# Reworked query/key feature map (elu + 1) in the attention phase: ScalarE and VectorE formulation, hand-off semaphores and PSUM bank release

A Trainium2 kernel in raw Bass, reviewed for correctness before it was run.

## The reference

~~~python
import numpy as np
import jax
import jax.numpy as jnp
def _softmax(x, axis=-1):
    return jax.nn.softmax(x, axis=axis)
def _gelu(x):
    return jax.nn.gelu(x, approximate=True)
def _silu(x):
    return jax.nn.silu(x)
def _sigmoid(x):
    return jax.nn.sigmoid(x)
def _layernorm(x, axis=-1, eps=1e-05):
    m = jnp.mean(x, axis=axis, keepdims=True)
    v = jnp.var(x, axis=axis, keepdims=True)
    return (x - m) / jnp.sqrt(v + eps)
def _scatter_add(tgt, idx, src, axis=0):
    return tgt.at[idx].add(src)
def _segment_sum(src, seg, n):
    return jax.ops.segment_sum(src, seg, n)
kernel_name = 'mk_vit_tower_d1_tok_img1024_r4_a1b711'
def setup_inputs(seed: int=0):
    np.random.seed(seed)
    _w = jnp.asarray
    def _rec_inputs():
        import jax
        import jax.numpy as jnp
        _rk = jax.random.key(seed)
        x = -0.000125008 + 0.999885 * jax.random.normal(jax.random.fold_in(_rk, 1), (16, 512, 256, 4), jnp.float32)
        return x
    x = _rec_inputs()
    def _L0_tok_setup():
        import jax, jax.numpy as jnp
        import numpy as np
        key = jax.random.key(seed)
        k1, k2, k3 = jax.random.split(key, 3)
        B, H, I, O, Dp1 = (4, 512, 256, 256, 4)
        x = jax.random.normal(k1, (B, H, I, Dp1), dtype=jnp.float32)
        weight = 0.1 * jax.random.normal(k2, (O, Dp1), dtype=jnp.float32)
        weighted_sum = 0.1 * jax.random.normal(k3, (O, I), dtype=jnp.float32)
        return {'x': x, 'weight': weight, 'weighted_sum': weighted_sum}
    _L0_tok_all = _L0_tok_setup()
    _L0_tok_in = {k: v for k, v in _L0_tok_all.items() if k in ('weight', 'weighted_sum')}
    del _L0_tok_all
    def _L0_attn_setup():
        import jax, jax.numpy as jnp
        import numpy as np
        B, S, D, H, DH, FF = (2, 1024, 256, 16, 64, 1024)
        def _ln(x, g, b):
            m = x.mean(-1, keepdims=True)
            v = ((x - m) ** 2).mean(-1, keepdims=True)
            return (x - m) * jax.lax.rsqrt(v + 1e-05) * g + b
        def _phi(x, proj):
            return jax.nn.elu(x @ proj) + 1.0
        key = jax.random.key(seed)
        ks = jax.random.split(key, 10)
        s = 0.02
        return {'x': jax.random.normal(ks[0], (B, S, D), jnp.float32), 'wq': jax.random.normal(ks[1], (D, H * DH), jnp.float32) * s, 'wk': jax.random.normal(ks[2], (D, H * DH), jnp.float32) * s, 'wv': jax.random.normal(ks[3], (D, H * DH), jnp.float32) * s, 'wo': jax.random.normal(ks[4], (H * DH, D), jnp.float32) * s, 'proj': jax.random.normal(ks[5], (DH, DH), jnp.float32) / np.sqrt(DH).astype(np.float32), 'w1': jax.random.normal(ks[6], (D, FF), jnp.float32) * s, 'b1': jnp.zeros((FF,), jnp.float32), 'w2': jax.random.normal(ks[7], (FF, D), jnp.float32) * s, 'b2': jnp.zeros((D,), jnp.float32), 'g1': jnp.ones((D,), jnp.float32), 'beta1': jnp.zeros((D,), jnp.float32), 'g2': jnp.ones((D,), jnp.float32), 'beta2': jnp.zeros((D,), jnp.float32)}
    _L0_attn_all = _L0_attn_setup()
    _L0_attn_in = {k: v for k, v in _L0_attn_all.items() if k in ('wq', 'wk', 'wv', 'wo', 'proj', 'w1', 'b1', 'w2', 'b2', 'g1', 'beta1', 'g2', 'beta2')}
    del _L0_attn_all
    def _L0_ffn_setup():
        import jax, jax.numpy as jnp
        import numpy as np
        B, S, H = (2, 512, 256)
        E_DYN, E_FIX = (8, 1)
        I_DYN, I_FIX = (128, 512)
        TOP_K = 4
        TOP_P = 0.75
        JITTER_EPS = 0.1
        CAPACITY_FACTOR = 1.25
        MIN_CAPACITY = 4
        def _sparse_mixer(scores):
            T = scores.shape[0]
            rows = jnp.arange(T)
            masked_scores = scores
            mults, sels = ([], [])
            for _ in range(TOP_K):
                thr = jnp.max(masked_scores, axis=-1, keepdims=True)
                sel = jnp.argmax(masked_scores, axis=-1)
                factor = jnp.maximum(jnp.abs(scores), jnp.abs(thr))
                jmask = (thr - scores) / factor > 2.0 * JITTER_EPS
                gates = jax.nn.softmax(jnp.where(jmask, -jnp.inf, masked_scores), axis=-1)
                mult = jnp.take_along_axis(gates, sel[:, None], axis=-1)[:, 0]
                masked_scores = masked_scores.at[rows, sel].set(-jnp.inf)
                mults.append(mult)
                sels.append(sel)
            return (jnp.stack(mults, axis=-1), jnp.stack(sels, axis=-1))
        key = jax.random.key(seed)
        k = jax.random.split(key, 8)
        sc = 0.02
        return {'hidden_states': jax.random.normal(k[0], (B, S, H), jnp.float32), 'gate_w': jax.random.normal(k[1], (E_DYN + E_FIX, H), jnp.float32) * sc, 'dyn_gate_w': jax.random.normal(k[2], (E_DYN, I_DYN, H), jnp.float32) * sc, 'dyn_up_w': jax.random.normal(k[3], (E_DYN, I_DYN, H), jnp.float32) * sc, 'dyn_down_w': jax.random.normal(k[4], (E_DYN, H, I_DYN), jnp.float32) * sc, 'sh_gate_w': jax.random.normal(k[5], (E_FIX, I_FIX, H), jnp.float32) * sc, 'sh_up_w': jax.random.normal(k[6], (E_FIX, I_FIX, H), jnp.float32) * sc, 'sh_down_w': jax.random.normal(k[7], (E_FIX, H, I_FIX), jnp.float32) * sc}
    _L0_ffn_all = _L0_ffn_setup()
    _L0_ffn_in = {k: v for k, v in _L0_ffn_all.items() if k in ('gate_w', 'dyn_gate_w', 'dyn_up_w', 'dyn_down_w', 'sh_gate_w', 'sh_up_w', 'sh_down_w')}
    del _L0_ffn_all
    return {'x': x, 'L0_tok_weight': _L0_tok_in['weight'], 'L0_tok_weighted_sum': _L0_tok_in['weighted_sum'], 'L0_attn_wq': _L0_attn_in['wq'], 'L0_attn_wk': _L0_attn_in['wk'], 'L0_attn_wv': _L0_attn_in['wv'], 'L0_attn_wo': _L0_attn_in['wo'], 'L0_attn_proj': _L0_attn_in['proj'], 'L0_attn_w1': _L0_attn_in['w1'], 'L0_attn_b1': _L0_attn_in['b1'], 'L0_attn_w2': _L0_attn_in['w2'], 'L0_attn_b2': _L0_attn_in['b2'], 'L0_attn_g1': _L0_attn_in['g1'], 'L0_attn_beta1': _L0_attn_in['beta1'], 'L0_attn_g2': _L0_attn_in['g2'], 'L0_attn_beta2': _L0_attn_in['beta2'], 'L0_ffn_gate_w': _L0_ffn_in['gate_w'], 'L0_ffn_dyn_gate_w': _L0_ffn_in['dyn_gate_w'], 'L0_ffn_dyn_up_w': _L0_ffn_in['dyn_up_w'], 'L0_ffn_dyn_down_w': _L0_ffn_in['dyn_down_w'], 'L0_ffn_sh_gate_w': _L0_ffn_in['sh_gate_w'], 'L0_ffn_sh_up_w': _L0_ffn_in['sh_up_w'], 'L0_ffn_sh_down_w': _L0_ffn_in['sh_down_w']}
def reference(x, L0_tok_weight, L0_tok_weighted_sum, L0_attn_wq, L0_attn_wk, L0_attn_wv, L0_attn_wo, L0_attn_proj, L0_attn_w1, L0_attn_b1, L0_attn_w2, L0_attn_b2, L0_attn_g1, L0_attn_beta1, L0_attn_g2, L0_attn_beta2, L0_ffn_gate_w, L0_ffn_dyn_gate_w, L0_ffn_dyn_up_w, L0_ffn_dyn_down_w, L0_ffn_sh_gate_w, L0_ffn_sh_up_w, L0_ffn_sh_down_w):
    import jax
    import jax.numpy as jnp
    def _L0_tok_ref(x, weight, weighted_sum):
        import jax, jax.numpy as jnp
        import numpy as np
        return jnp.einsum('bhid,oi,od->bho', x, weighted_sum, weight)
    def _L0_attn_ref(x, wq, wk, wv, wo, proj, w1, b1, w2, b2, g1, beta1, g2, beta2):
        import jax, jax.numpy as jnp
        import numpy as np
        B, S, D, H, DH, FF = (2, 1024, 256, 16, 64, 1024)
        def _ln(x, g, b):
            m = x.mean(-1, keepdims=True)
            v = ((x - m) ** 2).mean(-1, keepdims=True)
            return (x - m) * jax.lax.rsqrt(v + 1e-05) * g + b
        def _phi(x, proj):
            return jax.nn.elu(x @ proj) + 1.0
        b, s, d = x.shape
        h = _ln(x, g1, beta1)
        q = _phi((h @ wq).reshape(b, s, H, DH), proj)
        k = _phi((h @ wk).reshape(b, s, H, DH), proj)
        v = (h @ wv).reshape(b, s, H, DH)
        qs = jnp.moveaxis(q, 1, 0)
        ks_ = jnp.moveaxis(k, 1, 0)
        vs = jnp.moveaxis(v, 1, 0)
        def step(carry, qkv_t):
            kv, ksum = carry
            q_t, k_t, v_t = qkv_t
            kv = kv + k_t[..., :, None] * v_t[..., None, :]
            ksum = ksum + k_t
            num = jnp.einsum('bhd,bhde->bhe', q_t, kv)
            den = jnp.einsum('bhd,bhd->bh', q_t, ksum) + 1e-06
            return ((kv, ksum), num / den[..., None])
        kv0 = jnp.zeros((b, H, DH, DH), x.dtype)
        ks0 = jnp.zeros((b, H, DH), x.dtype)
        _, outs = jax.lax.scan(step, (kv0, ks0), (qs, ks_, vs))
        attn = jnp.moveaxis(outs, 0, 1).reshape(b, s, H * DH) @ wo
        x = x + attn
        h2 = _ln(x, g2, beta2)
        x = x + (jax.nn.gelu(h2 @ w1 + b1, approximate=False) @ w2 + b2)
        return x
    def _L0_ffn_ref(hidden_states, gate_w, dyn_gate_w, dyn_up_w, dyn_down_w, sh_gate_w, sh_up_w, sh_down_w):
        import jax, jax.numpy as jnp
        import numpy as np
        B, S, H = (2, 512, 256)
        E_DYN, E_FIX = (8, 1)
        I_DYN, I_FIX = (128, 512)
        TOP_K = 4
        TOP_P = 0.75
        JITTER_EPS = 0.1
        CAPACITY_FACTOR = 1.25
        MIN_CAPACITY = 4
        def _sparse_mixer(scores):
            T = scores.shape[0]
            rows = jnp.arange(T)
            masked_scores = scores
            mults, sels = ([], [])
            for _ in range(TOP_K):
                thr = jnp.max(masked_scores, axis=-1, keepdims=True)
                sel = jnp.argmax(masked_scores, axis=-1)
                factor = jnp.maximum(jnp.abs(scores), jnp.abs(thr))
                jmask = (thr - scores) / factor > 2.0 * JITTER_EPS
                gates = jax.nn.softmax(jnp.where(jmask, -jnp.inf, masked_scores), axis=-1)
                mult = jnp.take_along_axis(gates, sel[:, None], axis=-1)[:, 0]
                masked_scores = masked_scores.at[rows, sel].set(-jnp.inf)
                mults.append(mult)
                sels.append(sel)
            return (jnp.stack(mults, axis=-1), jnp.stack(sels, axis=-1))
        Bv, Sv, Hv = hidden_states.shape
        T = Bv * Sv
        x = hidden_states.reshape(T, Hv)
        full_logits = x @ gate_w.T
        dyn_logits = full_logits[:, :E_DYN]
        probs = jax.nn.softmax(dyn_logits, axis=-1)
        sorted_p = jnp.sort(probs, axis=-1)[:, ::-1]
        csum = jnp.cumsum(sorted_p, axis=-1)
        dyn_k = jnp.minimum(jnp.sum(csum < TOP_P, axis=-1) + 1, TOP_K)
        mult, sel = _sparse_mixer(dyn_logits)
        slot_valid = jnp.arange(TOP_K)[None, :] < dyn_k[:, None]
        mult = jnp.where(slot_valid, mult, 0.0)
        rows = jnp.arange(T)
        rw = jnp.zeros((T, E_DYN), x.dtype).at[rows[:, None], sel].add(mult)
        rw = rw / jnp.sum(rw, axis=-1, keepdims=True)
        mask_dyn = (rw > 0).astype(jnp.int32)
        cap = max(int(np.ceil(T / E_DYN * CAPACITY_FACTOR)), MIN_CAPACITY)
        mask_dyn = mask_dyn * (jnp.cumsum(mask_dyn, axis=0) <= cap)
        expert_mask = jnp.concatenate([mask_dyn, jnp.ones((T, E_FIX), jnp.int32)], axis=-1)
        maskf = expert_mask.astype(x.dtype)
        gw = jax.nn.softmax(jnp.where(expert_mask == 0, -jnp.inf, full_logits), axis=-1)
        gd = rw * jnp.sum(gw[:, :E_DYN], axis=-1, keepdims=True)
        global_w = jnp.concatenate([gd, gw[:, E_DYN:]], axis=-1) * maskf
        g = jnp.einsum('th,eih->tei', x, dyn_gate_w)
        u = jnp.einsum('th,eih->tei', x, dyn_up_w)
        y_dyn = jnp.einsum('tei,ehi->teh', jax.nn.silu(g) * u, dyn_down_w)
        out = jnp.einsum('te,teh->th', global_w[:, :E_DYN], y_dyn)
        gs = jnp.einsum('th,fih->tfi', x, sh_gate_w)
        us = jnp.einsum('th,fih->tfi', x, sh_up_w)
        y_sh = jnp.einsum('tfi,fhi->tfh', jax.nn.silu(gs) * us, sh_down_w)
        out = out + jnp.einsum('tf,tfh->th', global_w[:, E_DYN:], y_sh)
        return out.reshape(Bv, Sv, Hv)
    h = _L0_tok_ref(x, L0_tok_weight, L0_tok_weighted_sum)
    h = h + _L0_attn_ref(_layernorm(h, axis=-1), L0_attn_wq, L0_attn_wk, L0_attn_wv, L0_attn_wo, L0_attn_proj, L0_attn_w1, L0_attn_b1, L0_attn_w2, L0_attn_b2, L0_attn_g1, L0_attn_beta1, L0_attn_g2, L0_attn_beta2)
    h = h + _L0_ffn_ref(_layernorm(h, axis=-1), L0_ffn_gate_w, L0_ffn_dyn_gate_w, L0_ffn_dyn_up_w, L0_ffn_dyn_down_w, L0_ffn_sh_gate_w, L0_ffn_sh_up_w, L0_ffn_sh_down_w)
    return h
_drawn_inputs = setup_inputs
def setup_inputs(seed=0):
    import zlib
    import numpy as np
    out = dict(_drawn_inputs(seed))
    spreads = {'L0_attn_b1': (0.0, 0.301),
     'L0_attn_b2': (0.0, 0.1),
     'L0_attn_g1': (1.0, 0.6),
     'L0_attn_beta1': (0.0, 0.627),
     'L0_attn_g2': (1.0, 0.6),
     'L0_attn_beta2': (0.0, 0.8)}
    factors = {'L0_attn_wq': 8.0,
     'L0_attn_wk': 8.0,
     'L0_attn_proj': 8.0,
     'L0_ffn_gate_w': 8.0,
     'L0_ffn_dyn_gate_w': 8.0,
     'L0_ffn_dyn_up_w': 8.0,
     'L0_ffn_dyn_down_w': 8.0,
     'L0_ffn_sh_gate_w': 3.915,
     'L0_ffn_sh_up_w': 3.854,
     'L0_ffn_sh_down_w': 3.865}
    for name, (base, spread) in spreads.items():
        noise = np.random.default_rng([zlib.crc32(name.encode()), seed]).standard_normal(out[name].shape)
        drawn = base * np.exp(spread * noise) if base else spread * noise
        out[name] = jnp.asarray(drawn.astype(out[name].dtype))
    for name, factor in factors.items():
        out[name] = (out[name] * factor).astype(out[name].dtype)
    return out
~~~

## The kernel before

This version passed the check below.

Parts that the change does not touch are left out, as marked.

~~~python
import math
from contextlib import ExitStack
import concourse.bass as bass
from concourse import mybir
F32 = mybir.dt.float32
F16 = mybir.dt.float16
U32 = mybir.dt.uint32
ALU = mybir.AluOpType
ACT = mybir.ActivationFunctionType
AX = mybir.AxisListType
P = 128
T = 512
SEQS = 16
D = 256
DT = D // P
XK = 8
HEADS = 16
DH = 64
QT = HEADS * DH // P
VW = DH + 1
CH = 4
EPS = 1e-5
DEN_EPS = 1e-6
HALF = T // 2
XS = XK // 2
FEATS = 8
QK_GROUPS = 2 * QT * DT // 4
VALS = 4
FEAT_ORDER = (0, 4, 1, 5, 2, 6, 3, 7)
DENSE = ((("f", 0),), (("f", 1), ("f", 2)), (("p", 0), ("f", 3)), (("v", 0), ("v", 1)), (("f", 4),),
         (("f", 5), ("f", 6)), (("f", 7), ("v", 2)), (("v", 3),))
OUT_BANK = 1
TURNS = 6 * CH - 2
EXP_LN_SET = 6
EXP_LN_SET = 6
TOK_SCALE = 256.0
V_SCALE = 64.0
WO_SCALE = 64.0
PHI_DOWN = 16.0
QK_SCALE = 1 / PHI_DOWN
# ... lines 41 to 44 left out
def after(u, n):
    return u[0] + (u[1] + n) // 2, (u[1] + n) % 2
def some(value):
    return type(value) is not int or value > 0
def exp_ln_tables(nc, act):
# ... lines 50 to 60 left out
def attention_phase(nc, io, w1_w, w2_w, mlp_loaded):
    with ExitStack() as ctx:
        def sb(name, shape, dt=F32):
            return ctx.enter_context(nc.sbuf_tensor(name, [P, *shape], dt))
        def sem(name):
            return ctx.enter_context(nc.semaphore(name))
# ... lines 67 to 76 left out
        with ExitStack() as pre:
            def tmp(name, shape, dt=F32):
                return pre.enter_context(nc.sbuf_tensor(name, [P, *shape], dt))
# ... lines 80 to 87 left out
            ps = [pre.enter_context(nc.psum_tensor(f"pre_ps{i}", [P, 512], F32)) for i in range(2)]
            loaded = pre.enter_context(nc.semaphore("w_loaded"))
            made = pre.enter_context(nc.semaphore("const_made"))
            zeroed = pre.enter_context(nc.semaphore("proj_zeroed"))
            tok_mul = pre.enter_context(nc.semaphore("tok_mul"))
            tok_hi = pre.enter_context(nc.semaphore("tok_hi"))
            tok_lo = pre.enter_context(nc.semaphore("tok_lo"))
            qk_mm = pre.enter_context(nc.semaphore("qk_mm"))
            qk_hi = pre.enter_context(nc.semaphore("qk_hi"))
            qk_lo = pre.enter_context(nc.semaphore("qk_lo"))
            vo_hi = pre.enter_context(nc.semaphore("vo_hi"))
            proj_loaded = pre.enter_context(nc.semaphore("proj_loaded"))
            def qk_cols(n):
                return slice(n // DT * 4 * P, (n // DT + 1) * 4 * P)
            with nc.Block() as block:
# ... lines 103 to 136 left out
                def _(act):
                    act.dma_start(wqkT[:, 0:QT, :], io["wqT"].rearrange("(t p) n -> p t n", p=P)).then_inc(proj_loaded, 16)
                    act.dma_start(wqkT[:, QT:2 * QT, :], io["wkT"].rearrange("(t p) n -> p t n", p=P)).then_inc(proj_loaded, 16)
                    for k in range(XK):
# ... lines 141 to 143 left out
                        nc.scalar.activation(qk_h[:, k % DT, qk_cols(k)], ps[k % 2][:, :], ACT.Copy,
                                             scale=QK_SCALE).then_inc(qk_hi, 1)
                    act.wait_ge(loaded, 96)
                    nc.scalar.activation(wv_h[:, :, :], wv_w[:, :, :], ACT.Copy, scale=V_SCALE).then_inc(vo_hi, 1)
                    nc.scalar.activation(wo_h[:, :, :], wo_w[:, :, :], ACT.Copy, scale=WO_SCALE).then_inc(vo_hi, 1)
                @block.vector
                def _(ve):
# ... lines 151 to 183 left out
        nh, nl = sb("nh", [DT, T], F16), sb("nl", [DT, T], F16)
        ez, rz, fz = sb("ez", [2, 2, HALF]), sb("rz", [2, 2, HALF]), sb("fz", [2, 2, HALF])
        qkh, qkl = sb("qkh", [2 * QT, T], F16), sb("qkl", [2 * QT, T], F16)
        vh, vl = sb("vh", [CH, HEADS, VW], F16), sb("vl", [CH, HEADS, VW], F16)
# ... lines 188 to 192 left out
        sh, sl = sb("sh", [4, 4, P], F16), sb("sl", [4, 4, P], F16)
        dn, rd = sb("dn", [2, 4]), sb("rd", [2, 4])
        on = sb("on", [2, 4, DH])
        oh, ol = sb("oh", [2, 4 * DH], F16), sb("ol", [2, 4 * DH], F16)
        ot = sb("ot", [2, QT, T], F16)
        at = sb("at", [DT, HALF])
        def bank(name, dt=F32):
            return ctx.enter_context(nc.psum_tensor(name, [P, 2048 // (4 if dt == F32 else 2)], dt))
        pM = bank("pM")
        pF = [bank("pF0"), bank("pF1")]
        pS = bank("pS")
        pO = [bank("pO0"), bank("pO1")]
        pT = bank("pT", F16)
        pKV = bank("pKV")
        x_loaded = [sem(f"x_loaded{i}") for i in range(XS)]
        xh_ready, xl_ready, tok_done = sem("xh_ready"), sem("xl_ready"), sem("tok_done")
        h_ready, mean_done, xc_ready, sq_ready, var_done = (
            sem("h_ready"), sem("mean_done"), sem("xc_ready"), sem("sq_ready"), sem("var_done"))
        rs_step = sem("rs_step")
        x0_ready, tn_ready, nh_ready, nl_ready = sem("x0_ready"), sem("tn_ready"), sem("nh_ready"), sem("nl_ready")
        h_stored, x0_stored = sem("h_stored"), sem("x0_stored")
        qk_done, e_ready, z_read, f_ready, fh_ready, fl_ready = (
            sem("qk_done"), sem("e_ready"), sem("z_read"), sem("f_ready"), sem("fh_ready"), sem("fl_ready"))
        v_done, vh_ready, vl_ready, v_ones = sem("v_done"), sem("vh_ready"), sem("vl_ready"), sem("v_ones")
        s_done, sm_ready, sh_ready = sem("s_done"), sem("sm_ready"), sem("sh_ready")
        sl_ready = [sem("sl_even"), sem("sl_odd")]
        o_done, dn_ready, rd_ready, on_ready, oh_ready, ol_ready = (
            sem("o_done"), sem("dn_ready"), sem("rd_ready"), sem("on_ready"), sem("oh_ready"), sem("ol_ready"))
        turned, turn_read = sem("turned"), sem("turn_read")
        kv_done, kvt_ready, kva_ready, kvh_ready, kvl_ready = (
            sem("kv_done"), sem("kvt_ready"), sem("kva_ready"), sem("kvh_ready"), sem("kvl_ready"))
        at_done, at_ready, at_stored = sem("at_done"), sem("at_ready"), sem("at_stored")
        NKV = 4 * (CH - 1)
        UNITS = 2 * SEQS
        def quad_heads(q):
            return [8 * (q // 2) + q % 2 + 2 * k for k in range(4)]
        def score_place(h):
            return 2 * (h // 8) + h % 2, (h % 8) // 2
        def key_turn(i, c, part):
            return count(i, TURNS, 6 * c + 2 * part + 1)
        def output_turn(i, c, g):
            return count(i, TURNS, 6 * c + (2, 4, 5, 6)[g] if c < CH - 1 else 6 * c + g + 1)
        def run(engine, steps):
            def step(name, *args):
# ... lines 237 to 404 left out
        def _(pe):
# ... lines 406 to 411 left out
            def mix(u, k):
                if k == 0 and some(units(u, 5, -4)):
                    pe.wait_ge(rs_step, units(u, 5, -4))
                pe.wait_ge(xh_ready, units(u, XS, k + 1))
                pe.wait_ge(xl_ready, units(u, XS, k + 1))
                for t in range(2):
                    for m in range(DT):
                        cols = slice(m * P, (m + 1) * P)
                        mm = three(pM[:, m * HALF:(m + 1) * HALF], tok_h[:, 2 * k + t, cols], tok_l[:, 2 * k + t, cols],
                                   xh[:, k, t, :], xl[:, k, t, :], k == t == m == 0, k == XS - 1 and t == 1)
                mm.then_inc(tok_done, 1)
            def mean(u):
                pe.wait_ge(h_ready, units(u, 1, 1))
                for t in range(DT):
                    mm = pe.matmul(pM[:, 0:HALF], ones[:, :], hT[:, t, :], start=(t == 0), stop=(t == DT - 1))
                mm.then_inc(mean_done, 1)
            def var(u):
                pe.wait_ge(sq_ready, units(u, 1, 1))
                for t in range(DT):
                    mm = pe.matmul(pM[:, 0:HALF], ones[:, :], sq[:, t, :], start=(t == 0), stop=(t == DT - 1))
                mm.then_inc(var_done, 1)
            def bank_free(w, before):
                kind, n, back = before
                if kind == "f" and some(units(w, FEATS, n + 1 - FEATS * back)):
                    pe.wait_ge(f_ready, units(w, FEATS, n + 1 - FEATS * back))
                elif kind == "v" and some(units(w, VALS, n + 1 - VALS * back)):
                    pe.wait_ge(vl_ready, units(w, VALS, n + 1 - VALS * back))
                elif kind == "p":
                    pe.wait_ge(at_ready, units(w, 1, -1))
            def features(w, n, bank_no, before):
                if n == 0:
                    pe.wait_ge(nh_ready, units(w, DT, DT))
                    pe.wait_ge(nl_ready, units(w, DT, DT))
                bank_free(w, before)
                for b in range(2):
                    j = 2 * FEAT_ORDER[n] + b
                    cols = slice(j * P, (j + 1) * P)
                    for t in range(DT):
                        mm = three(pF[bank_no][:, b * HALF:(b + 1) * HALF], qk_h[:, t, cols], qk_l[:, t, cols],
                                   nh[:, t, half(w)], nl[:, t, half(w)], b == t == 0, t == DT - 1)
                mm.then_inc(qk_done, 1)
            def values(w, n, bank_no, before):
                bank_free(w, before)
                c = 2 * w[1] + n // 2
                toks, cols = slice(c * P, (c + 1) * P), slice(n % 2 * T, (n % 2 + 1) * T)
                for t in range(DT):
                    mm = three(pF[bank_no][:, :], nh[:, t, toks], nl[:, t, toks], wv_h[:, t, cols], wv_l[:, t, cols],
                               t == 0, t == DT - 1)
                mm.then_inc(v_done, 1)
            def project(u, before):
                bank_free(after(u, 2 - before[2] * (before[0] == "p")), before)
                pe.wait_ge(turn_read, output_turn(u[0], 2 * u[1] + 1, 3))
                for m in range(DT):
                    cols = slice(m * P, (m + 1) * P)
                    for t in range(QT):
                        mm = three(pF[OUT_BANK][:, m * HALF:(m + 1) * HALF], wo_h[:, t, cols], wo_l[:, t, cols],
                                   ot[:, 0, t, half(u)], ot[:, 1, t, half(u)], m == t == 0, t == QT - 1)
                mm.then_inc(at_done, 1)
            def scores(i, c, q):
                toks = slice(c * P, (c + 1) * P)
                pe.wait_ge(fl_ready, units((i, c // 2), FEATS, 4 if q < 2 else FEATS))
                n = 4 * c + q
                if some(count(i, 16, n)):
                    pe.wait_ge(sm_ready, count(i, 16, n))
                for k, h in enumerate(quad_heads(q)):
# ... lines 477 to 481 left out
            def keys(i, c, part):
                toks = slice(c * P, (c + 1) * P)
                if part == 1:
                    pe.wait_ge(fl_ready, units((i, c // 2), FEATS, FEATS))
                if some(key_turn(i, c, part) - 1):
                    pe.wait_ge(turn_read, key_turn(i, c, part) - 1)
                for half_no, src in enumerate((qkh, qkl)):
# ... lines 489 to 533 left out
            def turn(i, c, g):
                n = 4 * c + g
                if some(output_turn(i, c, g) - 1):
                    pe.wait_ge(turn_read, output_turn(i, c, g) - 1)
                pe.wait_ge(oh_ready, count(i, 16, n + 1))
# ... lines 539 to 547 left out
        def _(act):
            exp_ln_tables(nc, act)
            def split(u, k):
                act.wait_ge(x_loaded[k], units(u, 16, 16))
                if some(units(u, XS, k + 1 - XS)):
                    act.wait_ge(tok_done, units(u, XS, k + 1 - XS))
                nc.scalar.activation(xh[:, k, :, :], xs[:, k, :, :], ACT.Copy).then_inc(xh_ready, 1)
            def h(u):
                act.wait_ge(tok_done, units(u, XS, XS))
                if some(units(u, 1, 0)):
                    act.wait_ge(h_stored, units(u, 16, 0))
                    act.wait_ge(xc_ready, units(u, 1, 0))
                nc.scalar.activation(hT[:, :, :], pM[:, :].rearrange("p (m n) -> p m n", m=DT), ACT.Copy,
                                     scale=1 / TOK_SCALE).then_inc(h_ready, 1)
            def centre(u):
                act.wait_ge(xc_ready, units(u, 1, 1))
                nc.scalar.activation(sq[:, :, :], xc[:, :, :], ACT.Square).then_inc(sq_ready, 1)
            def rstd(u):
                act.wait_ge(var_done, units(u, 1, 1))
                if some(units(u, DT, 0)):
                    act.wait_ge(tn_ready, units(u, DT, 0))
                nc.scalar.activation(lnt[:, :], pM[:, 0:HALF], ACT.Ln, bias=EPS).then_inc(rs_step, 1)
                act.wait_ge(rs_step, units(u, 5, 1))
                nc.scalar.activation(r0[:, :], lnt[:, :], ACT.Exp, scale=-0.5).then_inc(rs_step, 1)
                act.wait_ge(rs_step, units(u, 5, 2))
                nc.scalar.activation(r1[:, :], r0[:, :], ACT.Square).then_inc(rs_step, 1)
                act.wait_ge(rs_step, units(u, 5, 3))
                nc.scalar.activation(lnt[:, :], r1[:, :], ACT.Ln, scale=-EPS, bias=1.0 + EPS).then_inc(rs_step, 1)
                act.wait_ge(rs_step, units(u, 5, 4))
                nc.scalar.activation(r1[:, :], lnt[:, :], ACT.Exp, scale=-0.5).then_inc(rs_step, 1)
            def normed(u):
                if some(units(u, VALS, -VALS)):
                    act.wait_ge(v_done, units(u, VALS, -VALS))
                for m in range(DT):
                    act.wait_ge(tn_ready, units(u, DT, m + 1))
                    nc.scalar.activation(nh[:, m, u[1] * HALF:(u[1] + 1) * HALF], tn[:, m, :], ACT.Identity,
                                         bias=b1[:, m:m + 1]).then_inc(nh_ready, 1)
            def features(w, n, bank_no, before):
                s = n % 2
                act.wait_ge(qk_done, units(w, FEATS, n + 1))
                if some(units(w, FEATS, n - 1)):
                    act.wait_ge(e_ready, units(w, FEATS, n - 1))
                nc.scalar.activation(rz[:, s, :, :], pF[bank_no][:, :].rearrange("p (b n) -> p b n", b=2), ACT.Relu,
                                     scale=-PHI_DOWN).then_inc(z_read, 1)
                act.wait_ge(z_read, units(w, FEATS, n + 1))
                if some(units(w, FEATS, n - 1)):
                    act.wait_ge(f_ready, units(w, FEATS, n - 1))
                nc.scalar.activation(ez[:, s, :, :], rz[:, s, :, :], ACT.Exp, scale=-1.0,
                                     bias=-math.log(PHI_DOWN)).then_inc(e_ready, 1)
            def values(w, n, bank_no, before):
                c, eight = 2 * w[1] + n // 2, n % 2
                act.wait_ge(v_done, units(w, VALS, n + 1))
                nc.scalar.activation(vh[:, c, 8 * eight:8 * eight + 8, 0:DH],
                                     pF[bank_no][:, :].rearrange("p (h e) -> p h e", e=DH), ACT.Copy,
                                     scale=1 / V_SCALE).then_inc(vh_ready, 1)
            def scores_split(i, c, q):
                n = 4 * c + q
                act.wait_ge(sm_ready, count(i, 16, n + 1))
                last = count(i, 16, 4 * (c - 1) + (2 if q < 2 else 4))
                if some(last):
                    act.wait_ge(o_done, last)
                nc.scalar.activation(sh[:, q, :, :], sm[:, n % 2, :, :], ACT.Copy).then_inc(sh_ready, 1)
            def turn(i, c, g):
                act.wait_ge(turned, output_turn(i, c, g))
                if some(units((i, c // 2), 1, -1)):
                    act.wait_ge(at_done, units((i, c // 2), 1, -1))
                nc.scalar.activation(ot[:, :, 2 * g:2 * g + 2, c * P:(c + 1) * P],
                                     pT[:, 0:4 * P].rearrange("p (a f n) -> p a f n", a=2, f=2),
                                     ACT.Copy).then_inc(turn_read, 1)
            def outputs_split(i, c, g):
# ... lines 618 to 623 left out
                else:
                    last = count(i, TURNS, g - 1)
                if some(last):
                    act.wait_ge(turned, last)
                nc.scalar.activation(oh[:, n % 2, :], on[:, n % 2, :, :].rearrange("p a b -> p (a b)"),
# ... lines 629 to 639 left out
        def _(ve):
            def centre(u):
                ve.wait_ge(mean_done, units(u, 1, 1))
                if some(units(u, 1, 0)):
                    ve.wait_ge(sq_ready, units(u, 1, 0))
                    ve.wait_ge(x0_ready, units(u, 1, 0))
# ... lines 646 to 648 left out
            def x0_rows(u):
                ve.wait_ge(rs_step, units(u, 5, 2))
                ve.wait_ge(xc_ready, units(u, 1, 1))
                if some(units(u, 1, 0)):
                    ve.wait_ge(x0_stored, units(u, 16, 0))
                    ve.wait_ge(tn_ready, units(u, DT, 0))
                nc.vector.tensor_tensor(x0[:, :, :], xc[:, :, :], r0[:, :].unsqueeze(1).broadcast_to([P, DT, HALF]),
                                        ALU.mult).then_inc(x0_ready, 1)
            def normed(u):
                ve.wait_ge(rs_step, units(u, 5, 5))
                ve.wait_ge(x0_ready, units(u, 1, 1))
                if some(units(u, DT, 0)):
                    ve.wait_ge(nh_ready, units(u, DT, 0))
                    ve.wait_ge(nl_ready, units(u, DT, 0))
                for m in range(DT):
                    nc.vector.scalar_tensor_tensor(tn[:, m, :], x0[:, m, :], g1[:, m:m + 1], r1[:, :],
                                                   ALU.mult, ALU.mult).then_inc(tn_ready, 1)
                for m in range(DT):
                    cols = slice(u[1] * HALF, (u[1] + 1) * HALF)
                    ve.wait_ge(tn_ready, units(u, DT, m + 1))
                    ve.wait_ge(nh_ready, units(u, DT, m + 1))
                    nc.vector.scalar_tensor_tensor(nl[:, m, cols], tn[:, m, :], b1[:, m:m + 1], nh[:, m, cols],
                                                   ALU.add, ALU.subtract).then_inc(nl_ready, 1)
            def phi(w, n, bank_no):
                s = n % 2
                pair = 2 * FEAT_ORDER[n]
                ve.wait_ge(e_ready, units(w, FEATS, n + 1))
                if some(units(w, FEATS, n - 1)):
                    ve.wait_ge(fl_ready, units(w, FEATS, n - 1))
                nc.vector.scalar_tensor_tensor(fz[:, s, :, :], pF[bank_no][:, :].rearrange("p (b n) -> p b n", b=2), 0.0,
                                               ez[:, s, :, :], ALU.max, ALU.add).then_inc(f_ready, 1)
                ve.wait_ge(f_ready, units(w, FEATS, n + 1))
                nc.vector.tensor_copy(qkh[:, pair:pair + 2, w[1] * HALF:(w[1] + 1) * HALF],
                                      fz[:, s, :, :]).then_inc(fh_ready, 1)
            def values(w, n, bank_no, before):
                c, heads = 2 * w[1] + n // 2, slice(n % 2 * 8, n % 2 * 8 + 8)
                ve.wait_ge(vh_ready, units(w, VALS, n + 1))
                nc.vector.scalar_tensor_tensor(vl[:, c, heads, 0:DH], pF[bank_no][:, :].rearrange("p (h e) -> p h e", e=DH),
                                               1 / V_SCALE, vh[:, c, heads, 0:DH],
                                               ALU.mult, ALU.subtract).then_inc(vl_ready, 1)
            def project_read(u):
                ve.wait_ge(at_done, units(u, 1, 1))
                if some(units(u, 1, 0)):
                    ve.wait_ge(at_stored, units(u, 16, 0))
                nc.vector.tensor_scalar(at[:, :, :], pF[OUT_BANK][:, :].rearrange("p (m n) -> p m n", m=DT), 1 / WO_SCALE, None,
                                        ALU.mult).then_inc(at_ready, 1)
            def scores(i, c, q):
                n = 4 * c + q
                ve.wait_ge(s_done, count(i, 16, n + 1))
                if some(count(i, 16, n - 1)):
                    ve.wait_ge(sh_ready, count(i, 16, n - 1))
                    ve.wait_ge(sl_ready[q % 2], count(i, 8, 2 * c + q // 2))
# ... lines 701 to 708 left out
            def keys(i, c, part):
                ve.wait_ge(turned, key_turn(i, c, part))
                if some(count(i, NKV, 4 * c - 2 + 2 * part)):
                    ve.wait_ge(kv_done, count(i, NKV, 4 * c - 2 + 2 * part))
                nc.vector.tensor_copy(kt[:, :, 4 * part:4 * part + 4, :],
                                      pT[:, :].rearrange("p (a f n) -> p a f n", a=2, f=4)).then_inc(turn_read, 1)
            def outputs(i, c, g):
# ... lines 716 to 718 left out
                ve.wait_ge(o_done, count(i, 16, n + 1))
                nc.vector.tensor_scalar(dn[:, s, :], heads[:, :, DH], DEN_EPS / PHI_DOWN ** 2, None,
                                        ALU.add).then_inc(dn_ready, 1)
                ve.wait_ge(dn_ready, count(i, 16, n + 1))
                nc.vector.reciprocal(rd[:, s, :], dn[:, s, :]).then_inc(rd_ready, 1)
                ve.wait_ge(rd_ready, count(i, 16, n + 1))
                if some(count(i, 16, n - 1)):
                    ve.wait_ge(oh_ready, count(i, 16, n - 1))
                    ve.wait_ge(ol_ready, count(i, 16, n - 1))
# ... lines 728 to 730 left out
            def sums(i, c, g):
# ... lines 732 to 743 left out
                else:
# ... lines 745 to 750 left out
                    nc.vector.tensor_tensor(kvacc[:, pairs, :, :], kvacc[:, pairs, :, :], kvt[:, :, :, :],
                                            ALU.add).then_inc(kva_ready, 1)
            run(ve, dict(centre=centre, x0=x0_rows, normed=normed, phi=phi, values=values, project_read=project_read,
                         scores=scores, scores_split=scores_split, keys=keys, outputs=outputs, sums=sums))
        @block.gpsimd
        def _(gp):
            gp.memset(vh[:, :, :, DH:VW], 1.0).then_inc(v_ones, 1)
            gp.memset(vl[:, :, :, DH:VW], 0.0).then_inc(v_ones, 1)
            def split(u, k):
# ... lines 760 to 762 left out
                nc.gpsimd.tensor_tensor(xl[:, k, :, :], xs[:, k, :, :], xh[:, k, :, :], ALU.subtract).then_inc(xl_ready, 1)
            def phi(w, n, bank_no):
                pair = 2 * FEAT_ORDER[n]
                cols = slice(w[1] * HALF, (w[1] + 1) * HALF)
                gp.wait_ge(fh_ready, units(w, FEATS, n + 1))
                nc.gpsimd.tensor_tensor(qkl[:, pair:pair + 2, cols], fz[:, n % 2, :, :], qkh[:, pair:pair + 2, cols],
                                        ALU.subtract).then_inc(fl_ready, 1)
            def scores_split(i, c, q):
                if q % 2 == 0:
# ... lines 772 to 787 left out
FT = 8
EXPERTS = 8
SLOTS = 1280
TILES = SLOTS // P
TOP = 4
ST = 4
TOKENS = SEQS * T
DUMMIES = P
W1_SCALE = 64.0
W2_SCALE = 64.0
GATE_SCALE = 8.0
SH_SCALE = 16.0
SHD_SCALE = 16.0
FAR = 1.0e6
def mlp_phase(nc, io, w1_w, w2_w, mlp_loaded):
    with ExitStack() as ctx:
        def sb(name, shape, dt=F32):
            return ctx.enter_context(nc.sbuf_tensor(name, [P, *shape], dt))
        def sem(name):
            return ctx.enter_context(nc.semaphore(name))
# ... lines 808 to 833 left out
        with ExitStack() as pre:
            def tmp(name, shape, dt=F32):
                return pre.enter_context(nc.sbuf_tensor(name, [P, *shape], dt))
# ... lines 837 to 839 left out
            loaded = pre.enter_context(nc.semaphore("w2_loaded"))
            split_loaded = [mlp_loaded, mlp_loaded, *(pre.enter_context(nc.semaphore(n)) for n in (
                "sg_loaded", "sd_loaded", "gw_loaded"))]
            hi_ready = pre.enter_context(nc.semaphore("w2_hi"))
            made = pre.enter_context(nc.semaphore("made2"))
            filled = pre.enter_context(nc.semaphore("filled"))
            cleared = pre.enter_context(nc.semaphore("cleared"))
            splits = [(w1_w, w1_h, w1_l, W1_SCALE), (w2_w, w2_h, w2_l, W2_SCALE), (sg_w, sg_h, sg_l, SH_SCALE),
                      (sd_w, sd_h, sd_l, SHD_SCALE), (gw_w, gw_h, gw_l, GATE_SCALE)]
            with nc.Block() as block:
# ... lines 850 to 900 left out
                def _(act):
                    for (w, h, l, scale), arrived, value in zip(splits, split_loaded, (32, 32, 32, 16, 16)):
                        act.wait_ge(arrived, value)
                        nc.scalar.activation(h[:, :, :], w[:, :, :], ACT.Copy, scale=scale).then_inc(hi_ready, 1)
        x1, hb, hx = sb("x1", [DT, T]), sb("hb", [DT, T]), sb("hx", [DT, T])
        xc2, sq2, ln2, rs2, tn2 = sb("xc2", [DT, T]), sb("sq2", [DT, T]), sb("ln2", [T]), sb("rs2", [T]), sb("tn2", [DT, T])
# ... lines 907 to 928 left out
        def bank(name):
            return ctx.enter_context(nc.psum_tensor(name, [P, 512], F32))
# ... lines 931 to 1185 left out
        def _(act):
            def mean2(i):
# ... lines 1188 to 1190 left out
                for m in range(DT):
                    nc.scalar.activation(hb[:, m, :], hb_in[:, m, :], ACT.Identity,
                                         bias=vecs[:, 2, m:m + 1]).then_inc(hb_ready, 1)
            def centre2(i):
                for m in range(DT):
                    act.wait_ge(xc2_ready, count(i, DT, m + 1))
                    nc.scalar.activation(sq2[:, m, :], xc2[:, m, :], ACT.Square).then_inc(sq2_ready, 1)
            def var2(i):
                act.wait_ge(var2_done, count(i, 1, 1))
                if type(i) is int and i < 2:
                    exp_ln_tables(nc, act)
                nc.scalar.activation(ln2[:, :], pA[1][:, :], ACT.Ln, bias=EPS).then_inc(rs2_step, 1)
                act.wait_ge(rs2_step, count(i, 2, 1))
                if not at_start(i):
                    act.wait_ge(tn2_ready, count(i, DT, 0))
                nc.scalar.activation(rs2[:, :], ln2[:, :], ACT.Exp, scale=-0.5).then_inc(rs2_step, 1)
            def shift2(i):
                for m in range(DT):
# ... lines 1209 to 1211 left out
                    nc.scalar.activation(n2h[:, m, :], tn2[:, m, :], ACT.Identity,
                                         bias=vecs[:, 1, m:m + 1]).then_inc(n2h_ready, 1)
            def w1(i, before, js):
                for j in js:
# ... lines 1216 to 1218 left out
                    nc.scalar.activation(gz[:, j % 4, :], pW[j % 2][:, :], ACT.Gelu, scale=1 / W1_SCALE,
                                         bias=b1m[:, j:j + 1]).then_inc(gz_ready, 1)
            def mean3(i, before):
                for m in range(DT):
                    act.wait_ge(xc3_ready, count(i, DT, m + 1))
                    nc.scalar.activation(sq3[:, m, :], xc3[:, m, :], ACT.Square).then_inc(sq3_ready, 1)
            def gate_up(i, after, js):
                for j in js:
                    g = pW[0] if j % 2 == 0 else pA[0]
                    act.wait_ge(gu_done, count(i, 2 * ST, 2 * j + 1))
                    if j >= 2 or not at_start(i):
                        act.wait_ge(az_ready, count(i, ST, j - 1))
                    nc.scalar.activation(sz[:, j % 2, :], g[:, :], ACT.Silu, scale=1 / SH_SCALE).then_inc(sz_ready, 1)
            def rstd3(i):
                exp_ln_tables(nc, act)
                act.wait_ge(var3_done, count(i, 1, 1))
                nc.scalar.activation(ln3[:, :], pL[:, :], ACT.Ln, bias=EPS).then_inc(rs3_step, 1)
                act.wait_ge(rs3_step, count(i, 2, 1))
                if not at_start(i):
                    act.wait_ge(xn_ready, count(i, DT, 0))
                nc.scalar.activation(rs3[:, :], ln3[:, :], ACT.Exp, scale=-0.5).then_inc(rs3_step, 1)
            def logits(i):
                act.wait_ge(lg_done, count(i, 1, 1))
                if not at_start(i):
                    act.wait_ge(routed, count(i, 1, 0))
                nc.scalar.activation(lg[:, :, :], pL[:, 0:CH * (EXPERTS + 1)].rearrange("p (c e) -> p c e", c=CH),
                                     ACT.Copy, scale=1 / GATE_SCALE).then_inc(lg_ready, 1)
                act.wait_ge(route, count(i, ROUTE_STEPS, EXP1_AFTER))
                nc.scalar.activation(few[1][:, :, :], few[0][:, :, :], ACT.Exp).then_inc(route_exp, 1)
            def turn_rows(i, before):
                for half in range(2):
# ... lines 1250 to 1262 left out
            def counts(i):
                exp_ln_tables(nc, act)
                act.wait_ge(route, count(i, ROUTE_STEPS, EXP2_AFTER))
                nc.scalar.activation(e9[:, :, :], ml9[:, :, :], ACT.Exp).then_inc(route_exp, 1)
            def nothing(i, *rest):
                pass
# ... lines 1269 to 1272 left out
        def _(ve):
# ... lines 1274 to 1288 left out
            def shift2(i):
                for m in range(DT):
                    ve.wait_ge(tn2_ready, count(i, DT, m + 1))
                    ve.wait_ge(n2h_ready, count(i, DT, m + 1))
                    nc.vector.scalar_tensor_tensor(n2l[:, m, :], tn2[:, m, :], vecs[:, 1, m:m + 1], n2h[:, m, :],
                                                   ALU.add, ALU.subtract).then_inc(n2l_ready, 1)
            def w1(i, before, js):
                if js[0] == 0 and not at_start(i):
# ... lines 1297 to 1305 left out
            def w2(i, js):
# ... lines 1307 to 1312 left out
                for m in range(DT):
                    nc.vector.scalar_tensor_tensor(hp[:, m, :], pY[m][:, :], 1 / W2_SCALE, hx[:, m, :],
                                                   ALU.mult, ALU.add).then_inc(hp_ready, 1)
            def mean3(i, before):
                ve.wait_ge(mean3_done, count(i, 1, 1))
# ... lines 1318 to 1347 left out
            def down(i):
# ... lines 1349 to 1353 left out
                for c in range(CH):
                    nc.vector.scalar_tensor_tensor(ob[:, c, :], pY[c % 2][:, c // 2 * D:(c // 2 + 1) * D], w8[:, c:c + 1], ht[:, c, :],
                                                   ALU.mult, ALU.add).then_inc(ob_ready, 1)
            def flat(t):
                return t[:, :, :].rearrange("p c e -> p (c e)")
            def routing(i, lo, hi):
                E = EXPERTS
# ... lines 1361 to 1369 left out
                V = nc.vector
# ... lines 1371 to 1460 left out
                if hi == ROUTE_STEPS:
                    V.scalar_tensor_tensor(slot_u[:, :, :], slot_f[:, :, :], -1.0, w_f[:, :, :],
                                           ALU.add, ALU.add).then_inc(routed, 1)
                assert state[0] == ROUTE_STEPS, state
            def logits(i):
# ... lines 1466 to 1476 left out
        def _(gp):
            def rows(i):
# ... lines 1479 to 1484 left out
                for m in range(DT):
                    nc.gpsimd.tensor_tensor(x1[:, m, :], x0b[:, m, :], atb[:, m, :], ALU.add).then_inc(x1_ready, 1)
            def w1(i, before, js):
                for j in (j for j in js if j % 2 == 0):
# ... lines 1489 to 1492 left out
            def sums(i):
# ... lines 1494 to 1497 left out
                for m in range(DT):
                    nc.gpsimd.tensor_tensor(hx[:, m, :], hb[:, m, :], x1[:, m, :], ALU.add).then_inc(hx_ready, 1)
            def gate_up(i, after, js):
                for j in js:
# ... lines 1502 to 1552 left out
ROUTE_STEPS = 54
EXP1_AFTER = 2
MASK_AFTER = 28
EXP2_AFTER = 36
ROUTE_CUTS = (43, 47, 51, ROUTE_STEPS)
DYN_SCALE = 8.0
WCOLS = 2 * DT * P + D
GROUPS = TILES // 2
PG = 2 * GROUPS
PT = 2 * TILES
RING = 10
def routed_phase(nc, io):
    with ExitStack() as ctx:
        def sb(name, shape, dt=F32):
            return ctx.enter_context(nc.sbuf_tensor(name, [P, *shape], dt))
        def sem(name):
            return ctx.enter_context(nc.semaphore(name))
        def bank(name):
            return ctx.enter_context(nc.psum_tensor(name, [P, 512], F32))
# ... lines 1572 to 1594 left out
        PAIRS = EXPERTS // 2
# ... lines 1596 to 1688 left out
        def _(act):
            def split(i, e):
                act.wait_ge(w_in[e], count(i, 16, 16))
                if not at_start(i):
                    act.wait_ge(d_done, count(i, PG, (e - 1) * GROUPS))
                nc.scalar.activation(wh[:, e, :], wf[:, e, :], ACT.Copy, scale=DYN_SCALE).then_inc(wh_ready, 1)
            def silu(i, g):
                act.wait_ge(gu_done, count(i, PG, g + 1))
                if g >= 2 or not at_start(i):
                    act.wait_ge(az_ready, count(i, PG, g - 1))
                nc.scalar.activation(sz[:, g % 2, :], pG[g % 2][:, 0:2 * P], ACT.Silu,
                                     scale=1 / DYN_SCALE).then_inc(sz_ready, 1)
            def weigh(i, g):
                act.wait_ge(d_done, count(i, PG, g + 1))
                if g == 0:
                    act.wait_ge(lw_ready, count(i, 1, 1))
                for b in range(2):
# ... lines 1706 to 1708 left out
                    nc.scalar.activation(yb[:, n % 4, :], pD[g % 2][:, b * D:(b + 1) * D], ACT.Copy,
                                         scale=lw[:, n:n + 1]).then_inc(y_ready, 1)
            def body(i, more):
                for g in range(PG):
# ... lines 1713 to 1765 left out
        def _(gp):
            identity(nc, gp, ident[:, :], made, 0)
            def gather(i, n):
# ... lines 1769 to 1773 left out
                nc.gpsimd.indirect_dma_start(xg[:, n % RING, :], None, io["xrow_dram"],
                                             bass.IndirectOffsetOnAxis(gid[:, n, 0:1], 0)).then_inc(gathered[n % RING], 16)
            def add(i, g):
                for b in range(2):
                    n = 2 * g + b
# ... lines 1779 to 1803 left out
def build(nc, io):
    with ExitStack() as ctx:
        w1_w = ctx.enter_context(nc.sbuf_tensor("w1_w", [P, DT, FT * P], F32))
        w2_w = ctx.enter_context(nc.sbuf_tensor("w2_w", [P, FT, D], F32))
        mlp_loaded = ctx.enter_context(nc.semaphore("mlp_loaded"))
# ... lines 1809 to 1811 left out
def kernel(**inputs):
# ... lines 1813 to 1850 left out
    for name, v in arrays.items():
        launch[f"in_{name}"] = v
        io[name] = nc.dram_tensor(f"in_{name}", list(v.shape), mybir.dt.from_np(v.dtype), kind="ExternalInput").ap()
    io["out"] = nc.dram_tensor("out_rows", [TOKENS + DUMMIES, D], F32, kind="ExternalOutput").ap()
    for name in ("h_dram", "x0_dram", "at_dram"):
        io[name] = nc.dram_tensor(name, [SEQS, DT, P, T], F32, kind="Internal").ap()
    io["xrow_dram"] = nc.dram_tensor("xrow_dram", [TOKENS + DUMMIES, 2 * D], F16, kind="Internal").ap()
    io["list_dram"] = nc.dram_tensor("list_dram", [EXPERTS * SLOTS, 2], U32, kind="Internal").ap()
# ... lines 1859 to 1862 left out
~~~

## The change

The feature map elu(x) + 1, carried at 1/16 scale, is rewritten as min(exp(x), 1) + max(x, 0). ScalarE now makes both terms straight from the PSUM bank, and VectorE combines them from SBUF. The dependent Relu-to-Exp chain on ScalarE goes away, and TensorE may refill the bank after ScalarE's second read instead of waiting for VectorE. `e_ready` is dropped and `z_read` counts two increments per feature step.

~~~diff
--- before.py
+++ after.py
@@ -210,10 +210,10 @@
             sem("h_ready"), sem("mean_done"), sem("xc_ready"), sem("sq_ready"), sem("var_done"))
         rs_step = sem("rs_step")
         x0_ready, tn_ready, nh_ready, nl_ready = sem("x0_ready"), sem("tn_ready"), sem("nh_ready"), sem("nl_ready")
         h_stored, x0_stored = sem("h_stored"), sem("x0_stored")
-        qk_done, e_ready, z_read, f_ready, fh_ready, fl_ready = (
-            sem("qk_done"), sem("e_ready"), sem("z_read"), sem("f_ready"), sem("fh_ready"), sem("fl_ready"))
+        qk_done, z_read, f_ready, fh_ready, fl_ready = (
+            sem("qk_done"), sem("z_read"), sem("f_ready"), sem("fh_ready"), sem("fl_ready"))
         v_done, vh_ready, vl_ready, v_ones = sem("v_done"), sem("vh_ready"), sem("vl_ready"), sem("v_ones")
         s_done, sm_ready, sh_ready = sem("s_done"), sem("sm_ready"), sem("sh_ready")
         sl_ready = [sem("sl_even"), sem("sl_odd")]
         o_done, dn_ready, rd_ready, on_ready, oh_ready, ol_ready = (
@@ -432,9 +432,9 @@
                 mm.then_inc(var_done, 1)
             def bank_free(w, before):
                 kind, n, back = before
                 if kind == "f" and some(units(w, FEATS, n + 1 - FEATS * back)):
-                    pe.wait_ge(f_ready, units(w, FEATS, n + 1 - FEATS * back))
+                    pe.wait_ge(z_read, units(w, 2 * FEATS, 2 * (n + 1 - FEATS * back)))
                 elif kind == "v" and some(units(w, VALS, n + 1 - VALS * back)):
                     pe.wait_ge(vl_ready, units(w, VALS, n + 1 - VALS * back))
                 elif kind == "p":
                     pe.wait_ge(at_ready, units(w, 1, -1))
@@ -585,16 +585,13 @@
             def features(w, n, bank_no, before):
                 s = n % 2
                 act.wait_ge(qk_done, units(w, FEATS, n + 1))
                 if some(units(w, FEATS, n - 1)):
-                    act.wait_ge(e_ready, units(w, FEATS, n - 1))
-                nc.scalar.activation(rz[:, s, :, :], pF[bank_no][:, :].rearrange("p (b n) -> p b n", b=2), ACT.Relu,
-                                     scale=-PHI_DOWN).then_inc(z_read, 1)
-                act.wait_ge(z_read, units(w, FEATS, n + 1))
-                if some(units(w, FEATS, n - 1)):
                     act.wait_ge(f_ready, units(w, FEATS, n - 1))
-                nc.scalar.activation(ez[:, s, :, :], rz[:, s, :, :], ACT.Exp, scale=-1.0,
-                                     bias=-math.log(PHI_DOWN)).then_inc(e_ready, 1)
+                found = pF[bank_no][:, :].rearrange("p (b n) -> p b n", b=2)
+                nc.scalar.activation(ez[:, s, :, :], found, ACT.Exp, scale=PHI_DOWN,
+                                     bias=-math.log(PHI_DOWN)).then_inc(z_read, 1)
+                nc.scalar.activation(rz[:, s, :, :], found, ACT.Relu).then_inc(z_read, 1)
             def values(w, n, bank_no, before):
                 c, eight = 2 * w[1] + n // 2, n % 2
                 act.wait_ge(v_done, units(w, VALS, n + 1))
                 nc.scalar.activation(vh[:, c, 8 * eight:8 * eight + 8, 0:DH],
@@ -671,13 +668,13 @@
                                                    ALU.add, ALU.subtract).then_inc(nl_ready, 1)
             def phi(w, n, bank_no):
                 s = n % 2
                 pair = 2 * FEAT_ORDER[n]
-                ve.wait_ge(e_ready, units(w, FEATS, n + 1))
+                ve.wait_ge(z_read, units(w, 2 * FEATS, 2 * n + 2))
                 if some(units(w, FEATS, n - 1)):
                     ve.wait_ge(fl_ready, units(w, FEATS, n - 1))
-                nc.vector.scalar_tensor_tensor(fz[:, s, :, :], pF[bank_no][:, :].rearrange("p (b n) -> p b n", b=2), 0.0,
-                                               ez[:, s, :, :], ALU.max, ALU.add).then_inc(f_ready, 1)
+                nc.vector.scalar_tensor_tensor(fz[:, s, :, :], ez[:, s, :, :], 1 / PHI_DOWN, rz[:, s, :, :],
+                                               ALU.min, ALU.add).then_inc(f_ready, 1)
                 ve.wait_ge(f_ready, units(w, FEATS, n + 1))
                 nc.vector.tensor_copy(qkh[:, pair:pair + 2, w[1] * HALF:(w[1] + 1) * HALF],
                                       fz[:, s, :, :]).then_inc(fh_ready, 1)
             def values(w, n, bank_no, before):
~~~

## The check

The check is the build for the chip, then a run in the instruction-level simulator with its race detector on. The run must end, and the outputs must be finite and agree with the reference within bounds. The ways it can end:

A. it passes
B. a data race: two accesses to the same memory (SBUF, PSUM or DRAM) that nothing orders, a PSUM bank conflict among them
C. a semaphore race: a wait that different increments can meet, or an increment or clear that is not ordered with a wait and can change what the wait sees
D. deadlock or hang: instructions wait on each other for ever, whether the build finds the cycle, the simulator stops, or the run times out
E. NaN or inf turns up in an output or on the way
F. wrong values: finite, but they differ from the reference by more than the check allows
G. a read of memory that was never written or still holds another tile's data, or an access out of bounds
H. the build refuses the kernel: no space, an operand or instruction that the hardware rules do not allow, or a check of the builder such as low-precision accumulation
I. the chip stops the program with an error

## The review, before the run

**PSUM banks `pF`.** For a feature step the only readers are now the two ScalarE activations on `found`; VectorE no longer reads the bank. TensorE waits with `pe.wait_ge(z_read, units(w, 2 * FEATS, 2 * (n + 1 - FEATS * back)))`. Feature n of unit w ends at 16w + 2n + 2, which is the Relu's increment, and `back` subtracts 16 per unit. That matches. ScalarE completes in order, so this value covers the Exp read too. The "v" and "p" branches of `bank_free` are untouched and still wait on their own readers.

**`z_read` counts.** There are two increments per step, both from ScalarE in program order, and eight steps per unit. VectorE waits for `units(w, 2 * FEATS, 2 * n + 2)`, again the second increment. Over 32 units the count reaches 512, the same as the existing DMA counts such as `at_stored`. No second engine increments it.

**`ez` and `rz` slots (n % 2).** ScalarE waits for `f_ready` at `units(w, FEATS, n - 1)`, meaning phi n−2 has read both slots. For n = 0 this is 8w − 1, which is phi 6 of the previous unit and the same slot. `rz` now has a VectorE reader, and the moved wait precedes both writes.

**`fz`, `qkh`, `qkl`.** The waits on `fl_ready`, `f_ready` and `fh_ready` are unchanged. Overwriting `qkh` for the next sequence is still ordered behind earlier TensorE reads: `qk_done`, then ScalarE, then `z_read`, then VectorE.

**Deadlock.** ScalarE already waited for the same `f_ready` value inside this step. TensorE now waits for an earlier event than before, so no new cycle appears.

**Build.** `e_ready` has no remaining use in the code shown. Relu, Exp and the bias constant were already in use. The new `scalar_tensor_tensor` has two SBUF inputs, both starting at partition 0, in fp32. No rule is broken.

**Algebra.** `pF` holds x/16. The new code gives exp(x)/16, then min with 1/16, plus max(x/16, 0). That is (elu(x) + 1)/16, the same function as before.

**Range of the Exp.** This place deserves the least trust. The old code applied Relu with scale −16 first and then Exp with scale −1, so the exponent never exceeded −ln 16. The new `ACT.Exp, scale=PHI_DOWN, bias=-math.log(PHI_DOWN)` takes the raw x − 2.77. fp32 exp overflows above about 88.7, so any x above about 91.5 makes `ez` +inf.

The input spreads give the size of x:
- `g1` is exp(0.6 n), so its mean square is about 2.05. `beta1` adds 0.39, so the normalised row has rms about 1.56.
- `wq` and `wk` have spread 0.02 · 8 = 0.16. Over 256 terms, q and k have spread 0.16 · 16 · 1.56 ≈ 4.
- `proj` is normal/8 · 8, so its spread is 1. Over 64 terms x has spread about 32.

The limit of 91.5 lies at about 2.9 sigma. There are 8192 tokens · 1024 · 2 ≈ 16.8 million features, so roughly 0.2 %, tens of thousands, overflow. The largest x is near 170.

The `ALU.min` against 1/16 turns +inf into 0.0625, so `fz` and everything after it stay finite and right. No inf − inf or 0 · inf is formed. The final output would therefore agree with the reference if intermediates were not inspected. A simulator that requires finite instruction results stops at the first such Exp, since `ez` itself is written as inf. The Trainium skill page "ScalarE: Activation LUTs" also describes exp as overflowing far positive. The old ordering of Relu before Exp was precisely the guard against this.

The outcome thus depends on whether an inf held only in `ez` counts as a failure. With so many overflowing elements, a finite check on intermediates cannot miss it.

Chances: A 0.29, B 0.04, C 0.02, D 0.02, E 0.58, F 0.02, G 0.01, H 0.01, I 0.01.

Forecast: E

## The result

The version produced NaN or inf.

~~~text
NonfiniteError: dt.float32@pF0_set:[[512, 128], [1, 512]]_acted has 741 nonfinite elements, 1.13067626953125%
~~~

## Why

**The fault.** The change passes the raw feature value to the exponential:

`nc.scalar.activation(ez[:, s, :, :], found, ACT.Exp, scale=PHI_DOWN, bias=-math.log(PHI_DOWN)).then_inc(z_read, 1)`

The banks hold x/16, because `qk_h` was made with `QK_SCALE`. The instruction therefore computes exp(16 · x/16 − ln 16) = exp(x − 2.77). The fp32 exponential overflows above about 88.7, so every x above about 91.5 (a bank value above about 5.72) gives +inf.

Such values are common with these inputs. `L0_attn_wq`, `L0_attn_wk` and `L0_attn_proj` are each multiplied by 8, and `g1` and `beta1` widen the normalised row to an rms of about 1.56. That gives q and k a spread near 4 and x a spread near 32, which puts the limit at about 2.9 spreads.

**How the message comes about.** It names `pF0` over the pattern `[[512, 128], [1, 512]]` with the suffix `_acted`. This reads as the result of a ScalarE activation over the full bank `pF[0]`. The count fits: 741 / (128 · 512) = 741 / 65536 = 1.13067626953125 %.

Three activations shown read a whole `pF` bank: the Exp, the Relu and the `ACT.Copy` in `values`. Only the Exp can turn finite input into inf at these sizes. The feature matmuls that fill the bank are unchanged from the version that passed.

The run stops on the activation result. The later `ALU.min` with `1 / PHI_DOWN` would reduce +inf to 0.0625, but it comes after the check.

**Why the earlier version was free of it.** There `rz` held max(−x, 0), and Exp took it with `scale=-1.0`. The exponent was at most −ln 16 and `ez` at most 1/16. The clamp came before the exponential. The change moved it behind.

**Repair.** None is shown. The smallest one the evidence supports is to put back the two old activations in that order, with the `z_read` wait between them, and the old `phi`. VectorE then reads the bank again, so `bank_free` must go back to `f_ready`, and `e_ready` must return. That is the kernel before, which passed.

A variant keeps the early bank release. ScalarE writes max(−x, 0), takes the bounded Exp from it, and then writes Relu of `found` for VectorE. It needs a third activation and a wait or an explicit drain between the dependent steps; if each of the three activations increments `z_read`, every count takes three per step. Not run.

Either repair bounds the exponent, so it removes the inf itself and does not merely silence the check. The exponent alone accounts for the message; nothing in it points to the doubled `z_read` counts, the moved `f_ready` wait or the dropped `e_ready`.

**Not settled.** The message names neither the activation function nor the trip. The run stopped before the new hand-offs and the final values could be judged.

## On a chip

Probably only the checker objects: if the chip's Exp gives +inf or a large finite value there, the code's `ALU.min` with 1/16 yields the correct 0.0625. The Trainium skill page "ScalarE: Activation LUTs" says exp overflows far positive but does not state the value returned for such finite inputs, and no chip run is shown.

## The review in hindsight

The review was right, and the section on the range of the Exp decided it. It turned the instruction into "x − 2.77", set the limit at 91.5, and derived the spread of x from the input factors instead of assuming features of ordinary size. It also saw that `ALU.min` would hide the inf from everything after `ez`, and so left a wrong result (F) unlikely and weighed a pass (A) against a nonfinite intermediate (E).

The rate was too low for the instruction that was reported. The review estimated "roughly 0.2 %" over all features, while this one result had 1.13 %. A single normal spread for all of x leaves out the actual draws: `g1`, the weights and `proj` give each feature row its own width, and `beta1` gives each row a fixed offset. Which of these raised the rate was not worked out. The forecast did not depend on that figure.

The 0.29 left on A came from not knowing whether an inf confined to `ez` counts as a failure. The run answers that it does. The semaphore and bank arguments found no fault, but the run stopped too early to confirm them.

## What to carry to other kernels

When elu, softplus or a similar function is rewritten so that a clamp follows the exponential instead of preceding it, the algebra can be unchanged while the intermediate is no longer bounded by the clamp. Work out the largest exponent from the actual input scales and compare it with about 88.7 for fp32. A later min that restores the right value does not help where the activation's own result is checked for finiteness, so keep the clamp in front of the Exp.
